# A change to a kernel

A Trainium2 kernel in raw Bass. Each change is traced through the code before it is run; then its result is given, and at the end why.

## The inputs

From the reference program:

~~~python
kernel_name = 'mk_gnn_ffn_d1_gnn_r8_d37eb0'
~~~

The reference program's inputs, by name, type and shape:

~~~text
x: float32 [6250, 256]
src: int32 [100000]
dst: int32 [100000]
L0_gnn_W1: float32 [512, 256]
L0_gnn_g1: float32 [512]
L0_gnn_b1: float32 [512]
L0_gnn_W2: float32 [256, 512]
L0_gnn_g2: float32 [256]
L0_gnn_b2: float32 [256]
L0_ffn_W1: float32 [256, 1024]
L0_ffn_b1: float32 [1024]
L0_ffn_Wg: float32 [1024, 8]
L0_ffn_bg: float32 [8]
L0_ffn_Wd: float32 [8, 1024, 256]
L0_ffn_bd: float32 [8, 256]
~~~

## The kernel

This version passes the check below. Parts that the changes do not touch are left out, as marked.

~~~python
from contextlib import ExitStack
import concourse.bass as bass
from concourse import mybir
F32, F16, I32, F32R = mybir.dt.float32, mybir.dt.float16, mybir.dt.int32, mybir.dt.float32r
I16, U8 = mybir.dt.int16, mybir.dt.uint8
ACT = mybir.ActivationFunctionType
ALU = mybir.AluOpType
AX = mybir.AxisListType
P = 128
N, C, IC, HID, NEXP, NE = 6250, 256, 512, 1024, 8, 100000
EPS = 1e-5
NT = -(-N // P)
NP_ = NT * P
LAST = N - (NT - 1) * P
KC, KI, KH = C // P, IC // P, HID // P
# ... lines 16 to 59 left out
def gnn_ffn_kernel(nc, x, src, dst, w1t, g1, b1, w2t, g2, b2, fw1, fb1, fwg, fbg, fwd, fbd, out, upto=99):
    with ExitStack() as ctx:
# ... lines 62 to 65 left out
        def short_sem(name):
            m.early.append(early.enter_context(nc.semaphore(name)))
# ... lines 68 to 71 left out
        def middle_sem(name):
            m.middle.append(middle.enter_context(nc.semaphore(name)))
# ... lines 74 to 76 left out
        def at(name, off, shape, dt):
            return nc.alloc_sbuf_tensor_at(name, shape, dt, offset=base + off)
        R1, R2, R3, R4, R5 = 0, 52224, 102400, 152576, 177664
        END = 229368 - base
        m.at = at
# ... lines 82 to 92 left out
        m.wd_at, m.rows_at = R1, R1 + 4 * NEXP * KH * C
# ... lines 94 to 96 left out
        m.rows = at("rows", m.rows_at, [P, NT, RW], F32)
        m.w1 = at("fw1_parts", m.ff_at, [P, W1ITEMS, 2, 512], F16)
        m.end = END
        take = Place(m, R5)
# ... lines 101 to 153 left out
        m.sorted_rows = nc.dram_tensor("sorted_rows", [(NEXP + 1) * REG, RW], F32, kind="Internal").ap()
        m.sorted_h = nc.dram_tensor("sorted_h", [NEXP * REG + P, HID], F32, kind="Internal").ap()
# ... lines 156 to 177 left out
class Place:
    def __init__(self, m, start):
        self.m, self.next = m, start
    def __call__(self, name, shape, dt):
        size = mybir.dt.size(dt)
        for n in shape[1:]:
            size *= n
        t = self.m.at(name, self.next, shape, dt)
        self.next += -(-size // 32) * 32
        assert self.next <= self.m.end, (name, self.next - self.m.end)
        return t
# ... lines 189 to 202 left out
def prepare(nc, m, a):
# ... lines 204 to 212 left out
    at = lambda name, off, shape, dt: m.at(name, off, shape, dt)
# ... lines 214 to 218 left out
    take = Place(m, m.r3 + 37632)
# ... lines 220 to 224 left out
    take = Place(m, m.work)
# ... lines 226 to 243 left out
    S = m.short_sem
    s_pad, s_dst, s_src, s_low, s_words, s_packed, s_rows, s_kept = (S("a_" + n) for n in ("pad", "dst", "src", "low", "words", "packed", "rows", "kept"))
    s_const, s_oh, s_hist, s_histS, s_cnt, s_nrow = (S("a_" + n) for n in ("const", "oh", "hist", "histS", "cnt", "nrow"))
# ... lines 247 to 260 left out
    def sync(sp):
# ... lines 262 to 273 left out
        sp.dma_start(m.edge_rows, bass.AP(m.packed.tensor, 0, [[ROW, NROWS], [1, P]])).then_inc(s_rows, 16)
# ... lines 275 to 285 left out
    def scalar(act):
# ... lines 287 to 294 left out
        act.dma_start(m.x[:LAST, NT - 1, :], a.x[(NT - 1) * P:N, :]).then_inc(s_xb, 16)
# ... lines 296 to 318 left out
    def gpsimd(pool):
# ... lines 320 to 337 left out
        def gather(q):
            for i in range(*COUNTS[q]):
                pool.indirect_dma_start(near[:, i, :], None, m.packed.rearrange("(t p) -> t p", p=P),
                                        bass.IndirectOffsetOnAxis(ap=rowi[:, i:i + 1], axis=0)).then_inc(s_near[q], 16)
# ... lines 342 to 353 left out
        for j in range(WJ):
            pool.indirect_dma_start(edges[:, j, :], None, m.edge_rows,
                                    bass.IndirectOffsetOnAxis(ap=wi8[:, j:j + 1], axis=0)).then_inc(s_edges, 16)
# ... lines 357 to 372 left out
        for c in range(NR):
            pool.indirect_dma_start(lrow[:, c, :], None, m.edge_rows,
                                    bass.IndirectOffsetOnAxis(ap=lidx[:, c:c + 1], axis=0)).then_inc(s_lrow, 16)
        pool.wait_ge(s_gsrc, 1)
        pool.wait_ge(s_out, 16 * len(STORES))
    def tensor(pe):
        pe.wait_ge(s_oh, 3)
# ... lines 380 to 427 left out
    def vector(dve):
        link = chain_on(m, dve)
# ... lines 430 to 442 left out
        dve.scalar_tensor_tensor(half_words[:, :, 0], src_i[:, :], 2.0, low_i[:, :], ALU.mult, ALU.subtract).then_inc(s_words, 1)
        dve.wait_ge(s_const, 2)
        wide = lambda k, n: head_f[:, k, :].unsqueeze(2).to_broadcast([HP, NH, n])
        dve.tensor_tensor(oh_l[:, :, :], wide(0, P), m.iota_r[:HP, :].unsqueeze(1).to_broadcast([HP, NH, P]), ALU.is_equal).then_inc(s_oh, 1)
        high = m.iota_k[:HP, 0:NT].unsqueeze(1).to_broadcast([HP, NH, NT])
        dve.tensor_tensor(oh_h[:, :, :], wide(1, NT), high, ALU.is_equal).then_inc(s_oh, 1)
        dve.tensor_tensor(below[:, :, :], wide(1, NT), high, ALU.is_lt).then_inc(s_oh, 1)
# ... lines 450 to 491 left out
        dve.tensor_scalar(wn[:, :], wn[:, :], float(P), None, ALU.is_gt, ALU.add, accum_out=over[:, 0:1]).then_inc(s_over, 1)
# ... lines 493 to 498 left out
        dve.scalar_tensor_tensor(keyw[:, :, :], keyw[:, :, :], float(NT), bytes_of(edges[:, :, :])[:, :, :, 1], ALU.mult, ALU.add).then_inc(s_keyw, 1)
# ... lines 500 to 518 left out
        dve.tensor_scalar(over[:NG, 1:2], b8f[:, :], float(SLOTS), None, ALU.is_gt).then_inc(s_over, 1)
# ... lines 520 to 525 left out
        for i in range(NT):
# ... lines 527 to 536 left out
            dve.scalar_tensor_tensor(m.table1[:, i, C:], m.x[:, i, :], scale[:, i:i + 1], m.table1[:, i, :C],
                                     ALU.mult, ALU.subtract).then_inc(s_lo, 1)
# ... lines 539 to 547 left out
def store_table(sp, m, table, t0, t1, s_out):
    sp.dma_start(m.table_dram[t0 * P:t1 * P, :].rearrange("(t p) c -> p t c", p=P), table[:, t0:t1, :]).then_inc(s_out, 16)
# ... lines 550 to 564 left out
    order, at, extra = [], [], list(range(NBUILT, NG))
# ... lines 566 to 583 left out
def aggregate_tensors(m):
    a = Names()
    take = Place(m, m.work)
# ... lines 587 to 589 left out
    take = Place(m, x_at)
# ... lines 591 to 595 left out
    a.at, a.at_i, a.blk_i = take("x_at", [P, 1], F32), take("x_at_i", [1, 1], I32), take("x_blk_i", [1, 1], I32)
# ... lines 597 to 605 left out
    S = m.sem
    a.s_oh, a.s_build, a.s_adj = S("agg_oh"), S("agg_build"), S("agg_adj")
# ... lines 608 to 617 left out
def convert(m, a, args):
# ... lines 619 to 629 left out
    def load(sp, n):
        what, i = kind(n)
# ... lines 632 to 652 left out
    def store(sp, n):
        what, i = kind(n)
# ... lines 655 to 664 left out
    def high(act, n):
        what, i = kind(n)
# ... lines 667 to 693 left out
    def low(dve, n):
        what, i = kind(n)
# ... lines 696 to 721 left out
def one_hots(dve, m, n):
# ... lines 723 to 731 left out
    last.then_inc(a.s_oh, 1)
def build_group(pe, m, n):
    a, g = m.agg, n % GPB
    pe.wait_ge(a.s_oh, n + 1)
    if n >= 3:
        pe.wait_ge(a.s_adj, n - 2)
    at = 0
# ... lines 739 to 759 left out
def aggregate(nc, m, args, second, table, agg, dis, lead=None):
# ... lines 761 to 779 left out
    def again(eng, before, each, after=None):
# ... lines 781 to 849 left out
            def link(ins):
                ins.then_inc(a.x_init, 1)
                before.n += 1
                dve.wait_ge(a.x_init, before.n)
# ... lines 854 to 876 left out
            def link(ins, n):
                ins.then_inc(a.x_chain, 1)
                dve.wait_ge(a.x_chain, it * CHAIN + n)
# ... lines 880 to 1034 left out
    def p_again(pool):
        def each(it):
            pool.wait_ge(a.x_idx, it * 32 + 32)
            pool.sem_inc(a.x_seen, 1)
            for j in range(XT):
                pool.indirect_dma_start(m.xrows[:, j, :], None, m.table_dram,
                                        bass.IndirectOffsetOnAxis(ap=a.src[:, j:j + 1], axis=0)).then_inc(a.x_gat, 16)
# ... lines 1042 to 1067 left out
    def s_again(sp):
        def each(it):
# ... lines 1070 to 1072 left out
            for to, pad in ((a.src, m.src_pad), (a.dst, m.dst_pad)):
                sp.dma_start(to[:, :], pad[bass.ds(at, XT * P)].rearrange("(p j) -> p j", j=XT)).then_inc(a.x_idx, 16)
# ... lines 1075 to 1106 left out
    def link(ins):
        m.chained += 1
        ins.then_inc(m.s_chain, 1)
        dve.wait_ge(m.s_chain, m.chained)
    return link
def linear(nc, m, a):
    take = Place(m, m.work)
# ... lines 1114 to 1120 left out
    take = Place(m, m.r4)
# ... lines 1122 to 1125 left out
    S = m.middle_sem
# ... lines 1127 to 1155 left out
    with nc.Block(no_gpsimd_drain=True) as block:
# ... lines 1157 to 1167 left out
        def _(pool):
# ... lines 1169 to 1172 left out
            pool.tensor_tensor(w2_lo[:, :, :], raw2[:, :, :], w2_hi[:, :, :].bitcast(F32), ALU.subtract).then_inc(s_w2lo, 1)
# ... lines 1174 to 1177 left out
            pool.tensor_tensor(rs[:, :], ve[:, :], mh[:, :], ALU.pow).then_inc(s_rs, 1)
            def step(i, q, k, n):
# ... lines 1180 to 1184 left out
                pool.tensor_copy(four(h_hi, q), h_all[:, :, :, bass.ds(i * P, P)]).then_inc(s_hhi, 1)
            walk2(pool, step)
        @block.vector
        def _(dve):
# ... lines 1189 to 1191 left out
            def w_low(q):
                f0, f1 = HALVES[q]
                dve.wait_ge(s_whi, q + 1)
                dve.tensor_tensor(w_lo[:, :, f0:f1], raw[:, :, f0:f1], w_hi[:, :, f0:f1].bitcast(F32), ALU.subtract).then_inc(s_wlo, 1)
            def low(s, par):
                dve.wait_ge(s_uhi, s + 1)
                dve.tensor_tensor(u_lo[:, par, :, :], m.agg1[:, :, cols1(s)], u_hi[:, par, :, :].bitcast(F32),
                                  ALU.subtract).then_inc(s_ulo, 1)
# ... lines 1200 to 1214 left out
            dve.scalar_tensor_tensor(bnd[:, :], bnd[:, :], float(N) ** 0.5 + 1.0, babs[:, :], ALU.mult, ALU.add).then_inc(s_bnd, 1)
# ... lines 1216 to 1226 left out
            dve.tensor_tensor(m.aff_b1[:, :], m.bn_b1[:, :], tmp[:, :], ALU.subtract).then_inc(s_aff, 1)
            link(dve.tensor_scalar(one[:, 1:2], one[:, 0:1], 1e-6, 1.0 / 32768.0, ALU.max, ALU.mult))
            link(dve.reciprocal(one[:, 2:3], one[:, 1:2]))
            dve.tensor_scalar(one[:, 3:4].bitcast(I32), one[:, 2:3].bitcast(I32), 0x7F800000, None, ALU.bitwise_and).then_inc(s_sc, 1)
# ... lines 1231 to 1234 left out
            def split(i, q, n):
# ... lines 1236 to 1238 left out
                dve.tensor_tensor(four(h_lo, q), h_all[:, :, :, bass.ds(i * P, P)], four(h_hi, q).bitcast(F32), ALU.subtract).then_inc(s_split, 1)
            def table_low(i, bank):
                dve.wait_ge(s_thi, i + 1)
                dve.scalar_tensor_tensor(m.table2[:, bass.ds(i, 1), C:].rearrange("p a c -> p (a c)"), m.ps[:, bank, 0:C],
                                         m.dis2[:, bass.ds(i, 1)], m.table2[:, bass.ds(i, 1), :C].rearrange("p a c -> p (a c)"),
                                         ALU.mult, ALU.subtract).then_inc(s_tlo, 1)
# ... lines 1245 to 1253 left out
        def _(act):
# ... lines 1255 to 1284 left out
            def table_high(i, bank):
                act.wait_ge(s_mm2, i + (1 + 2))
                act.activation(m.table2[:, bass.ds(i, 1), :C].rearrange("p a c -> p (a c)"), m.ps[:, bank, 0:C], ACT.Copy,
                               scale=m.dis2[:, bass.ds(i, 1)]).then_inc(s_thi, 1)
# ... lines 1289 to 1336 left out
def finish_gnn(nc, m, a):
# ... lines 1338 to 1341 left out
    take = Place(m, m.work)
# ... lines 1343 to 1347 left out
    S = m.sem
    s_ve, s_mh, s_rs, s_aff, s_v, s_sum = (S("g_" + n) for n in ("ve", "mh", "rs", "aff", "v", "sum"))
# ... lines 1350 to 1356 left out
    assert take.next <= m.work + 6144
    def sync(sp):
        def load(q):
# ... lines 1360 to 1363 left out
            else:
                sp.dma_start(xr[:LAST, at, :], a.x[t0 * P:N, :]).then_inc(s_in[q % RG], 16)
# ... lines 1366 to 1368 left out
        for q in range(len(groups) - RG):
            sp.wait_ge(s_x1, done[q])
            load(q + RG)
            if q == 3:
                sp.dma_start(gw.wg_raw[:, :, :], a.fwg.rearrange("(k p) e -> p k e", p=P)).then_inc(gw.s_par, 16)
                sp.dma_start(gw.bg[:, :], bass.AP(a.fbg.tensor, 0, [[0, P], [1, NEXP]])).then_inc(gw.s_par, 16)
        sp.dma_start(m.w1[:, :, :, :].rearrange("p n h c -> p n (h c)"), m.w1_dram.rearrange("n p f -> p n f")).then_inc(gw.s_w1, 16)
        sp.wait_ge(s_h, len(pairs))
    def gpsimd(pool, beside):
# ... lines 1378 to 1380 left out
        pool.tensor_tensor(rs2[:, :], ve2[:, :], mh[:, :KC], ALU.pow).then_inc(s_rs, 1)
        for q, (t0, k) in enumerate(groups):
            t = slice(t0, t0 + k)
            pool.wait_ge(s_ve3, q + 1)
            pool.tensor_tensor(rs3[:, t], ve3[:, t], mh[:, t], ALU.pow).then_inc(s_rs3, 1)
            if q in beside:
                beside[q]()
    def vector(dve, beside):
        link = chain_on(m, dve)
# ... lines 1390 to 1397 left out
        dve.tensor_tensor(b2[:, :], m.bn_b2[:, :], tmp[:, :], ALU.subtract).then_inc(s_aff, 1)
        def residual(g):
# ... lines 1400 to 1404 left out
            dve.scalar_tensor_tensor(m.rows[:, t0:t0 + k, 0:C], m.ps[:, g % 4, 0:k * C].rearrange("p (t c) -> p t c", c=C), 0.0,
                                     xr[:, at:at + k, :], ALU.max, ALU.add).then_inc(s_x1, 1)
        def stats(g):
# ... lines 1408 to 1410 left out
            for i in range(t0, t0 + k):
                dve.bn_stats(st3[:, i, :], m.rows[:, i, 0:C]).then_inc(s_sum, 1)
            if t0 + k == sum(groups[q]):
# ... lines 1414 to 1420 left out
        def logit_weights():
# ... lines 1422 to 1424 left out
            dve.tensor_tensor(gw.wg[:, :, NEXP:], gw.wg_raw[:, :, :], gw.wg[:, :, 0:NEXP], ALU.subtract).then_inc(s_wg, 1)
# ... lines 1426 to 1443 left out
        dve.reciprocal(m.rows[:, :, C + 1], rs3[:, :])
        dve.tensor_copy(m.rows[:, :, C + 2], mv3[:, :, 0])
    def scalar(act, beside):
# ... lines 1447 to 1452 left out
        def normalise(q):
            t0, k = groups[q]
            act.wait_ge(s_shift3, q + 1)
            for i in range(t0, t0 + k):
                act.activation(m.rows[:, i, 0:C], m.rows[:, i, 0:C], ACT.Identity, bias=shift3[:, i:i + 1], scale=rs3[:, i:i + 1]).then_inc(m.s_normed, 1)
# ... lines 1458 to 1491 left out
def ffn_bounds(m, a):
    raw = m.at("w1f_abs", m.r1 + 20480, [P, KC, HID], F32)
    take = Place(m, m.r1 + 28672)
    wg_abs, babs = take("wg_abs", [P, KH, NEXP], F32), take("babs", [P, KH], F32)
    S = m.short_sem
# ... lines 1497 to 1509 left out
        link = chain_on(m, dve)
# ... lines 1511 to 1521 left out
def ffn_powers(m):
# ... lines 1523 to 1532 left out
    def on_vector(dve, stage):
        link = chain_on(m, dve)
        def power(out, bound):
            link(dve.tensor_scalar(out, bound, 1e-6, 1.0 / 32768.0, ALU.max, ALU.mult))
            link(dve.reciprocal(out, out))
            link(dve.tensor_scalar(out.bitcast(I32), out.bitcast(I32), 0x7F800000, None, ALU.bitwise_and))
        def inverse(out, x):
            link(dve.tensor_scalar(out.bitcast(I32), x.bitcast(I32), -1.0, float(254 << 23), ALU.mult, ALU.add))
# ... lines 1541 to 1548 left out
        elif stage == 1:
# ... lines 1550 to 1566 left out
QT, HFR, HRING = 4, 4, 6
# ... lines 1568 to 1571 left out
REG = 6400
MAXT = 56
assert MAXT * P >= N + NEXP * (P - 1) - P + 1 and REG >= NP_ + P
RW = C + 4
NQ = -(-NT // QT)
NPAIR = -(-NT // 2)
CHUNKS = NQ * KH
def gate_weights(m):
    g = Names()
    take = Place(m, m.work + 6144)
# ... lines 1582 to 1586 left out
def gate(nc, m, a, lead):
    rows = m.rows
    wg, bg = m.gw.wg, m.gw.bg
    take = Place(m, m.gw.next)
    tri, ones16 = take("tri", [P, P], F16), take("ones16", [P, P], F16)
    prio, run = take("prio", [P, NEXP], F32), take("run", [P, NEXP], F32)
    mx = take("mx", [P, QT], F32)
    now, powers = take("now", [P, QT, NEXP], F32), take("powers", [P, QT, NEXP], F32)
    total = take("total", [P, QT], F32)
# ... lines 1596 to 1602 stand in the diff
    limit, after, mine = take("limit", [64, NEXP], F32), take("after", [64, NEXP], F32), take("mine", [64, NEXP], F32)
    before, most, table = take("before", [64, 1], F32), take("most", [64, 1], F32), take("table", [64, 2], F32)
    within, twice, spread = take("within", [64, 1], F32), take("twice", [64, 1], F32), take("spread", [64, 64], F32)
# ... lines 1606 to 1618 stand in the diff
    s_aturn, s_dturn, s_hscat = S("q_aturn"), S("q_dturn"), S("q_hscat")
    (s_const, s_oh, s_rk, s_slot, s_scat, s_init, s_choose, s_place, s_lgfree, s_now, s_pow, s_prob, s_padded, s_table, s_tableT) = (S("i_" + n) for n in (
        "const", "oh", "rk", "slot", "scat", "init", "choose", "place", "lgfree", "now", "pow", "prob", "padded", "table", "tableT"))
    m.s_wd, m.s_tab, m.s_bdp, m.s_again = S("i_wd"), S("i_tab"), S("i_bdp"), S("i_again")
    m.s_rows = S("i_rows")
    s_bd0, s_bd, s_sel = S("i_bd0"), S("i_bd"), S("i_sel")
    LB, XB, TURN, RANKS = (3, 5), 4, 6, 256
    tiles = lambda i: min(QT, NT - QT * i)
    pair_tiles = lambda p: min(2, NT - 2 * p)
    highs_by_act = lambda c: sum(n % KH not in POOL_HIGH for n in range(c))
    turns_by_act = lambda c: sum(n % KH in ACT_TURNED for n in range(c))
    logit_bank = lambda i: LB[i % 2]
    rank_cols = lambda j: slice(RANKS + j * NEXP, RANKS + (j + 1) * NEXP)
    def blank(eng, at):
        eng.dma_start(m.sorted_h[at, :].rearrange("p (b c) -> p b c", c=C),
                      prow[:, 0:C].unsqueeze(1).to_broadcast([P, HID // C, C])).then_inc(s_padded, 16)
        eng.dma_start(m.sorted_rows[at, :], prow[:, :]).then_inc(s_padded, 16)
# ... lines 1636 to 1638 left out
    def pair_bank(p):
        bank = 7 if p == 1 else XB
        return m.ps[:, bank, :].rearrange("p (k n) -> p k n", k=KC)[:, :, 0:pair_tiles(p) * P]
    def wait_turned(eng, c):
        if c:
# ... lines 1644 to 1655 stand in the diff
        @block.sync
        def _(sp):
            lead.sync(sp)
            sp.wait_ge(s_const, 8)
            for e in range(NEXP + 1):
                blank(sp, slice(e * REG, e * REG + P))
            sp.wait_ge(s_bd0, 1)
            for half in range(2):
                sp.dma_start(bd[32 * half:32 * half + NEXP, :], a.fbd).then_inc(s_bd, 16)
            for e in range(0, NEXP, 2):
                n = KH // 2
                sp.dma_start(m.wd[:, e:e + 2, :, :, :, :].rearrange("p e k h t c -> p (e k) (h t c)"),
                             m.wd_dram[e * n:(e + 2) * n, :, :].rearrange("n p f -> p n f")).then_inc(m.s_wd, 16)
            sp.wait_ge(s_hscat, 16 * NT)
            sp.wait_ge(s_scat, 16 * NT)
            sp.sem_inc(m.s_rows, 1)
            sp.wait_ge(m.s_tab, 1)
            x_sync(sp)
        @block.gpsimd
        def _(pool):
            pool.iota(rows[:, :, C].bitcast(I32), [[P, NT]], base=0, channel_multiplier=1).then_inc(s_const, 1)
            pool.memset(tri[:, :], 1.0).then_inc(s_init, 1)
            pool.memset(prow[:, :], 0.0).then_inc(s_init, 1)
            pool.memset(valid[:, :], 1.0).then_inc(s_init, 1)
            pool.memset(sums[:, :, :], 0.0).then_inc(s_init, 1)
            pool.wait_ge(s_init, 4)
            pool.affine_select(out=tri[:, :], in_=tri[:, :], compare_op=ALU.is_ge, fill=0.0,
                               base=-1, pattern=[[1, P]], channel_multiplier=-1).then_inc(s_const, 1)
            pool.affine_select(out=valid[:, :], in_=valid[:, :], compare_op=ALU.is_ge, fill=0.0,
                               base=LAST - 1, pattern=[[0, 1]], channel_multiplier=-1).then_inc(s_const, 1)
            pool.iota(prow[:, C:C + 1].bitcast(I32), [[0, 1]], base=N, channel_multiplier=0).then_inc(s_const, 1)
            pool.iota(prio[:, :], [[-1, NEXP]], base=NEXP, channel_multiplier=0, allow_small_or_imprecise_dtypes=True).then_inc(s_const, 1)
            for t in (run, m.reg_base):
                pool.iota(t[:, :], [[REG, NEXP]], base=0, channel_multiplier=0, allow_small_or_imprecise_dtypes=True).then_inc(s_const, 1)
            for t in (tv, lane):
# ... lines 1691 to 1697 left out
                                   base=-32 * half, pattern=[[-1, NEXP]], channel_multiplier=1).then_inc(s_sel, 1)
            def high(c):
                i, h = divmod(c, KH)
                wide = tiles(i) * P
                pool.wait_ge(s_gelu, c + 1)
# ... lines 1703 to 1717 stand in the diff
                    if i < NQ:
                        high(KH * i + h)
                if i == 1:
# ... lines 1721 to 1729 stand in the diff
        @block.tensor
        def _(pe):
            def transpose(p):
                pe.wait_ge(m.s_normed, min(2 * p + 2, NT))
                if p >= 2:
                    pe.wait_ge(s_xt, p)
                bank = 7 if p == 1 else XB
                for j in range(pair_tiles(p)):
                    for k in range(KC):
                        last = pe.transpose(m.ps[:, bank, k * 2 * P + j * P:k * 2 * P + (j + 1) * P],
                                            rows[:, 2 * p + j, k * P:(k + 1) * P], m.id32[:, :])
                last.then_inc(s_tr, 1)
            def hidden(c):
                i, h = divmod(c, KH)
                wide = tiles(i) * P
# ... lines 1745 to 1754 left out
            def turn_and_logits(c):
# ... lines 1756 to 1759 left out
                if h == 0 and i >= 2:
                    pe.wait_ge(s_lgfree, i - 1)
                    pe.wait_ge(s_slot, i - 1)
                for j in range(tiles(i)):
                    for n, part in enumerate((h_hi, h_lo)):
                        tokens = part[:, c % HRING, j * P:(j + 1) * P]
                        pe.matmul(m.ps[:, TURN + c % 2, j * P:(j + 1) * P], tokens, m.id16[:, :], start=n == 0, stop=n == 1)
                        last = pe.matmul(m.ps[:, logit_bank(i), 16 * j:16 * j + 16], tokens, wg[:, h, :],
                                         start=h == 0 and j == 0 and n == 0, stop=h == KH - 1 and j == tiles(i) - 1 and n == 1)
                last.then_inc(s_mix, 1)
            def ranks(i):
                n, par = tiles(i), i % 2
                pe.wait_ge(s_oh, i + 1)
                if i >= 1:
                    pe.wait_ge(s_slot, i)
                for j in range(n):
                    pe.matmul(m.ps[:, logit_bank(i), rank_cols(j)], tri[:, :], oh[:, par, j, :], start=True, stop=j == 0)
                    for b in range(j):
                        pe.matmul(m.ps[:, logit_bank(i), rank_cols(j)], ones16[:, :], oh[:, par, b, :], start=False, stop=b == j - 1)
                for j in range(n):
                    last = pe.matmul(m.ps[:, logit_bank(i), rank_cols(QT)], ones16[:, :], oh[:, par, j, :],
                                     start=j == 0, stop=j == n - 1)
                last.then_inc(s_rk, 1)
            lead.tensor(pe, {16: lambda: transpose(0), 18: lambda: transpose(1)})
            pe.wait_ge(s_const, 9)
            for c in range(CHUNKS + 6):
                i, h = divmod(c, KH)
                if c < CHUNKS:
                    hidden(c)
                if h in (0, 4) and 2 * i + 2 + h // 4 < NPAIR:
# ... lines 1790 to 1796 stand in the diff
                last = pe.transpose(m.ps[0:1, XB, 64 * k:64 * k + 64], table[:, k:k + 1], m.id32[0:64, 0:64])
            last.then_inc(s_tableT, 1)
            pe.wait_ge(s_table, 2)
            pe.matmul(m.ps[:, XB, 0:64], m.ones[0:64, :], spread[:, :], start=True, stop=True).then_inc(s_tableT, 1)
            x_tensor(pe)
        @block.scalar
        def _(act):
# ... lines 1804 to 1808 left out
            def gelu(c):
                i, h = divmod(c, KH)
                wide = tiles(i) * P
# ... lines 1812 to 1816 left out
            def high(c):
                i, h = divmod(c, KH)
                wide = tiles(i) * P
# ... lines 1820 to 1825 left out
            def keep_turned(c):
# ... lines 1827 to 1831 left out
                act.activation(to, from_, ACT.Copy).then_inc(s_aturn, 1)
            def power(i):
                n = tiles(i)
                act.wait_ge(s_now, i + 1)
                if i >= 1:
                    act.wait_ge(s_prob, i)
                act.activation(powers[:, 0:n, :], now[:, 0:n, :], ACT.Tanh, scale=0.5).then_inc(s_pow, 1)
# ... lines 1839 to 1842 left out
            for c in range(CHUNKS + KH):
# ... lines 1844 to 1850 left out
                if h == 5 and 0 <= i - 1 < NQ:
                    power(i - 1)
                if LATER <= c < CHUNKS + LATER:
                    keep_turned(c - LATER)
            x_scalar(act)
        @block.vector
# ... lines 1857 to 1862 stand in the diff
            def low(c):
                i, h = divmod(c, KH)
                wide = tiles(i) * P
                if h in POOL_HIGH:
                    dve.wait_ge(s_phigh, c + 1 - highs_by_act(c + 1))
# ... lines 1868 to 1871 left out
                dve.scalar_tensor_tensor(h_lo[:, c % HRING, 0:wide], hf[:, c % HFR, 0:wide], m.beta[:, h:h + 1], h_hi[:, c % HRING, 0:wide],
                                         ALU.mult, ALU.subtract).then_inc(s_low, 1)
            def keep_turned(c):
# ... lines 1875 to 1879 left out
                dve.tensor_copy(to, from_).then_inc(s_dturn, 1)
            def choose(i):
                n, par = tiles(i), i % 2
                t = slice(0, n)
                def lk(ins, k):
                    ins.then_inc(s_choose, 1)
                    dve.wait_ge(s_choose, i * 7 + k)
                dve.wait_ge(s_mix, KH * (i + 1))
                if i >= 1:
                    dve.wait_ge(s_pow, i)
                ps = m.ps[:, logit_bank(i), 0:16 * n].rearrange("p (t e) -> p t e", e=16)
                l = now[:, t, :]
# ... lines 1892 to 1894 left out
                lk(dve.tensor_tensor(l, l, mx[:, t].unsqueeze(2).to_broadcast([P, n, NEXP]), ALU.subtract), 4)
                dve.sem_inc(s_lgfree, 1)
                dve.sem_inc(s_now, 1)
# ... lines 1898 to 1900 left out
                if n == 1:
                    link(dve.tensor_scalar(ohf[:, par, 0, :], ohf[:, par, 0, :], valid[:, 0:1], None, ALU.mult))
                dve.tensor_copy(oh[:, par, t, :], ohf[:, par, t, :]).then_inc(s_oh, 1)
            def place(i):
                n, par = tiles(i), i % 2
                t = slice(0, n)
                def lk(ins, k):
                    ins.then_inc(s_place, 1)
                    dve.wait_ge(s_place, i * 4 + k)
                dve.wait_ge(s_rk, i + 1)
                lk(dve.tensor_tensor(rk[:, t, :], m.ps[:, logit_bank(i), RANKS:RANKS + NEXP * n].rearrange("p (t e) -> p t e", e=NEXP),
                                     run[:, :].unsqueeze(1).to_broadcast([P, n, NEXP]), ALU.add), 1)
# ... lines 1913 to 1918 stand in the diff
                t = slice(0, n)
                dve.wait_ge(s_pow, i + 1)
                link(dve.tensor_scalar(powers[:, t, :], powers[:, t, :], -1.0, 1.0, ALU.mult, ALU.add))
                link(dve.reciprocal(powers[:, t, :], powers[:, t, :]))
                link(dve.tensor_reduce(total[:, t], powers[:, t, :], AX.X, ALU.add))
                link(dve.tensor_scalar(total[:, t], total[:, t], 2.0, -float(NEXP), ALU.mult, ALU.add))
                link(dve.reciprocal(total[:, t], total[:, t]))
                dve.tensor_scalar(rows[:, QT * i:QT * i + n, C + 3], total[:, t], m.inv_g[:, 0:1], None, ALU.mult).then_inc(s_prob, 1)
            def tile_table():
                ends = slice(4, 4 + NEXP)
                every = slice(0, 64)
                link(dve.scalar_tensor_tensor(count_i[:, :], run[every, :], float(P - 1), m.reg_base[every, :], ALU.add, ALU.subtract))
                dve.scalar_tensor_tensor(limit[:, :], run[every, :], -float(P), m.reg_base[every, :], ALU.add, ALU.subtract)
# ... lines 1932 to 1940 left out
                link(dve.tensor_scalar(after[:, :], sums[:, 0, ends], tv[:, 0:1], None, ALU.is_le, ALU.add, accum_out=table[:, 1:2]))
                dve.tensor_scalar(limit[:, :], limit[:, :], 0.0, None, ALU.max)
                link(dve.tensor_tensor(after[:, :], after[:, :], count[:, :], ALU.mult))
                dve.tensor_scalar(mine[:, :], m.iota_k[every, 0:NEXP], table[:, 1:2], None, ALU.is_equal)
# ... lines 1945 to 1947 left out
                link(dve.tensor_tensor(before[:, :], tv[:, :], before[:, :], ALU.subtract))
                link(dve.tensor_scalar(within[:, :], before[:, :], float(P), most[:, 0:1], ALU.mult, ALU.min))
                link(dve.scalar_tensor_tensor(table[:, 0:1], table[:, 1:2], float(REG), within[:, :], ALU.mult, ALU.add))
                dve.tensor_scalar(table[:, 1:2], table[:, 1:2], float(NEXP - 1), None, ALU.min).then_inc(s_table, 1)
                dve.wait_ge(s_tableT, 1)
                dve.tensor_copy(m.tile_tab[0:1, :, :].rearrange("p a t -> p (a t)"), m.ps[0:1, XB, 0:128]).then_inc(m.s_tab, 1)
                link(dve.scalar_tensor_tensor(twice[:, :], before[:, :], float(P), within[:, :], ALU.mult, ALU.subtract))
                dve.tensor_scalar(spread[:, :], m.id32[every, 0:64], twice[:, 0:1], None, ALU.mult).then_inc(s_table, 1)
                dve.wait_ge(s_tableT, 2)
                dve.tensor_scalar(m.again[:, :], m.ps[:, XB, 0:64], lane[:, 0:1], float(NP_), ALU.is_gt, ALU.mult).then_inc(m.s_again, 1)
            def bias_parts():
                dve.wait_ge(s_bd, 32)
                dve.wait_ge(s_sel, 3)
                link(dve.tensor_scalar(g_up[:, :].bitcast(I32), m.inv_g[0:64, :].bitcast(I32), -1.0, float(254 << 23), ALU.mult, ALU.add))
                link(dve.tensor_scalar(bd_parts[:, :], bd[:, :], g_up[:, 0:1], None, ALU.mult))
# ... lines 1963 to 1969 stand in the diff
            def first():
                for p in range(2):
# ... lines 1972 to 1977 stand in the diff
                if c < CHUNKS:
                    low(c)
                if h == 3 and 2 * i + 3 < NPAIR:
                    xt_low(2 * i + 3)
                if h == 7 and 2 * i + 4 < NPAIR:
                    xt_low(2 * i + 4)
                if 2 <= c < CHUNKS + 2:
# ... lines 1985 to 1993 stand in the diff
            tile_table()
            x_vector(dve)
# ... lines 1996 to 2005 stand in the diff
    h_hi, h_lo = take("h16_hi", [P, HB, KH, P], F16), take("h16_lo", [P, HB, KH, P], F16)
    assert take.next <= m.r5 + 9120
    S = m.sem
    s_turn, s_high, s_low, s_down, s_part, s_out, s_used = (S("j_" + n) for n in ("turn", "high", "low", "down", "part", "out", "used"))
    s_token = S("j_token")
    s_row = [S(f"j_row{q}") for q in range(BODY)]
    s_kept = [S(f"j_kept{q}") for q in range(BODY)]
    s_st = [S(f"j_st{q}") for q in range(HB)]
    def walk(eng, step):
        with eng.Fori(0, MAXT // BODY - 1) as k:
            for q in range(BODY):
                step(BODY * k + q, q, k, None)
        k = MAXT // BODY - 1
        for q in range(BODY):
            step(BODY * k + q, q, k, BODY * k + q)
    def by_chunk(t):
        return t.rearrange("p b k w -> p k b w")
    def sync(sp):
        for i in range(MAXT):
            q = i % BODY
            at = sp.value_load(m.tile_row[0:1, i:i + 1], min_val=0, max_val=NEXP * REG)
            if i >= BODY:
                sp.wait_ge(s_turn, i - BODY + 1)
            from_ = m.sorted_h[bass.ds(at, P), :].rearrange("(b t) (h w) -> h t b w", t=32, h=4)
            for h in range(4):
                sp.dma_start(kept[32 * h:32 * h + 32, q, :].rearrange("p (b w) -> p b w", b=4), from_[h]).then_inc(s_kept[q], 16)
    def gpsimd(pool):
        pool.sem_inc(s_out, HB)
        pool.sem_inc(s_used, BODY)
        pool.wait_ge(m.s_again, 1)
        for i in range(MAXT):
            q = i % BODY
            pool.wait_ge(s_row[q], 16 * (i // BODY + 1))
            if i >= HB:
                pool.wait_ge(s_st[q % HB], 16 * (i // HB))
                pool.sem_inc(s_used, 1)
            pool.tensor_tensor(token[:, q:q + 1], r[:, q, C:C + 1].bitcast(I32), m.again[:, i:i + 1], ALU.add).then_inc(s_token, 1)
            pool.wait_ge(s_part, i + (HB + 1))
            pool.tensor_tensor(outt[:, q % HB, :], part[:, q % HB, :], x1t[:, q % HB, :], ALU.add).then_inc(s_out, 1)
            pool.wait_ge(s_out, i + (HB + 1))
            pool.wait_ge(s_token, i + 1)
            pool.indirect_dma_start(a.out, bass.IndirectOffsetOnAxis(ap=token[:, q:q + 1], axis=0),
                                    outt[:, q % HB, :], None, bounds_check=N - 1, oob_is_err=False).then_inc(s_st[q % HB], 16)
        for s in s_st:
            pool.wait_ge(s, 16 * (MAXT // HB))
    def tensor(pe):
        pe.sem_inc(s_down, HB)
# ... lines 2053 to 2055 left out
        def step(i, q, k, n):
            e = pe.value_load(m.tile_exp[0:1, bass.ds(i, 1)], min_val=0, max_val=NEXP - 1)
            w = m.wd[:, bass.ds(e, 1), :, :, :, :].rearrange("p a k h t c -> p (a k) h t c")
            acc = m.ps[:, q % HB, 0:C]
            pe.wait_ge(s_part, i + 1)
            pe.matmul(acc, m.ones_r[:, :], m.bd_rows[:, bass.ds(e, 1), :].rearrange("p a c -> p (a c)"), start=True, stop=False)
            pe.wait_ge(s_low, i + (HB + 1))
            for c in range(KH):
                for h, half in ((h_hi, 0), (h_hi, 1), (h_lo, 0)):
                    last = pe.matmul(acc, h[:, q % HB, c, :], w[:, c // 2, half, c % 2, :], start=False, stop=h is h_lo and c == KH - 1)
            last.then_inc(s_down, 1)
        walk(pe, step)
    def scalar(act):
        act.sem_inc(s_part, HB)
        act.wait_ge(m.s_tab, 1)
        act.wait_ge(m.s_rows, 1)
        def load_row(i, q):
            at = act.value_load(m.tile_row[0:1, bass.ds(i, 1)], min_val=0, max_val=NEXP * REG)
            act.wait_ge(s_used, i + 1)
            act.dma_start(r[:, q, :], m.sorted_rows[bass.ds(at, P), :]).then_inc(s_row[q], 16)
        def high(i, q):
            act.wait_ge(s_turn, i + 1)
            act.wait_ge(s_down, i + 1)
            act.activation(h_hi[:, q % HB, :, :].rearrange("p k (b w) -> p k b w", b=4), by_chunk(back[:, q % HB, :, :, :]), ACT.Copy).then_inc(s_high, 1)
        def step(i, q, k, n):
            if n is None or n + 2 < MAXT:
                high(i + 2, (q + 2) % BODY)
            if n is None or n + 4 < MAXT:
                load_row(i + 4, (q + 4) % BODY)
            act.wait_ge(s_row[q], k * 16 + 16)
            act.wait_ge(s_out, i + 1)
            act.activation(x1t[:, q % HB, :], r[:, q, 0:C], ACT.Identity, bias=r[:, q, C + 2:C + 3], scale=r[:, q, C + 1:C + 2])
            act.wait_ge(s_down, i + (HB + 1))
            act.activation(part[:, q % HB, :], m.ps[:, q % HB, 0:C], ACT.Copy, scale=r[:, q, C + 3:C + 4]).then_inc(s_part, 1)
# ... lines 2090 to 2094 left out
    def vector(dve):
        dve.sem_inc(s_low, HB)
        def turn(i, q, uses):
            dve.wait_ge(s_kept[q], uses)
            dve.wait_ge(s_low, i + 1)
            dve.transpose(back[:, q % HB, :, :, :].rearrange("p b k w -> p (b k w)"), kept[:, q, :]).then_inc(s_turn, 1)
        def step(i, q, k, n):
            if n is None or n + 2 < MAXT:
                turn(i + 2, (q + 2) % BODY, k * 64 + 64 * ((q + 2) // BODY + 1))
            dve.wait_ge(s_high, i + 1)
            dve.wait_ge(s_down, i + 1)
            dve.tensor_tensor(h_lo[:, q % HB, :, :].rearrange("p k (b w) -> p k b w", b=4), by_chunk(back[:, q % HB, :, :, :]),
                              h_hi[:, q % HB, :, :].rearrange("p k (b w) -> p k b w", b=4), ALU.subtract).then_inc(s_low, 1)
# ... lines 2108 to 2132 left out
~~~

## The check

Each version is built for the chip and then run in the instruction-level simulator with its race detector on. The run must end, and the outputs must be finite and agree with the reference within bounds. A version can fail by a data race, a semaphore race, a deadlock, NaN or inf, wrong values, a read of memory that it has not written, or a refusal by the build. The simulator fills memory that was never written with NaN and refuses most reads of bytes that still belong to an earlier tile.

## Change 1, to the kernel above

~~~diff
--- before.py
+++ after.py
@@ -1596,7 +1596,7 @@
     sc, best = take("sc", [P, QT, NEXP], F32), take("best", [P, QT], F32)
     oh, ohf = take("oh", [P, 2, QT, NEXP], F16), take("ohf", [P, 2, QT, NEXP], F32)
     rk, slotf, slot = take("rk", [P, QT, NEXP], F32), take("slotf", [P, QT], F32), take("slot", [P, NT], I32)
-    valid = take("valid", [P, 1], F32)
+    valid, aside = take("valid", [P, 1], F32), take("aside", [P, 1], F32)
     prow = take("prow", [P, RW], F32)
     tv, count_i, count = take("tv", [64, 1], F32), take("count_i", [64, NEXP], I32), take("count", [64, NEXP], F32)
     sums = take("sums", [64, 2, 4 + NEXP], F32)
@@ -1606,13 +1606,17 @@
     m.again, lane = take("again", [P, 64], I32), take("lane", [P, 1], F32)
     bd, bd_parts, own = take("bd", [64, C], F32), take("bd_parts", [64, C], F32R), take("own", [64, NEXP], F32)
     m.ones_r, g_up = take("ones_r", [64, P], F32R), take("g_up", [64, 1], F32)
-    m.bd_rows = m.at("bd_rows", m.rows_at, [64, NEXP, C], F32R)
+    m.bd_rows = m.at("bd_rows", m.rows_at + 16 * RW * 4, [64, NEXP, C], F32R)
     take = Place(m, m.ff_at + 8192)
     xt_hi, xt_lo = take("q_xt_hi", [P, 2, KC, QT * P], F16), take("q_xt_lo", [P, 2, KC, QT * P], F16)
     hf = take("q_hf", [P, HFR, QT * P], F32)
     h_hi, h_lo = take("q_h16_hi", [P, HRING, QT * P], F16), take("q_h16_lo", [P, HRING, QT * P], F16)
-    turned = take("turned", [P, 2, QT, 4, KH, 32], F32)
+    turned = [take(f"turned{n}", [P, QT, 4, KH, 32], F32) for n in range(2)]
     assert take.next <= m.r5 + 9120
+    turned.append(m.at("turned2", m.rows_at, [P, QT, 4, KH, 32], F32))
+    LENT = 16
+    assert LENT * RW * 4 >= 4 * QT * HID
+    buffer_of = [0, 1, 0, 1, 0, 2, 1, 0, 2, 1, 0, 2, 1]
     S = m.sem
     s_tr, s_xthi, s_xt, s_up, s_gelu, s_ahigh, s_phigh, s_low, s_mix = (S("q_" + n) for n in (
         "tr", "xthi", "xt", "up", "gelu", "ahigh", "phigh", "low", "mix"))
@@ -1644,12 +1648,15 @@
             eng.wait_ge(s_aturn, turns_by_act(c))
             eng.wait_ge(s_dturn, c - turns_by_act(c))
     def room_turned(eng, i):
-        if i >= 2:
-            eng.wait_ge(s_hscat, 16 * QT * (i - 1))
+        held = [n for n in range(i) if buffer_of[n] == buffer_of[i]]
+        if held:
+            eng.wait_ge(s_hscat, 16 * QT * (held[-1] + 1))
+        elif buffer_of[i] == 2:
+            eng.wait_ge(s_scat, 16 * LENT)
     def turned_views(c):
         i, h = divmod(c, KH)
         n = tiles(i)
-        return (turned[:, i % 2, 0:n, :, h, :],
+        return (turned[buffer_of[i]][:, 0:n, :, h, :],
                 m.ps[:, TURN + c % 2, 0:n * P].rearrange("p (j b w) -> p j b w", b=4, w=32))
     x_sync, x_gpsimd, x_tensor, x_scalar, x_vector = experts(nc, m, a)
     with nc.Block(no_gpsimd_drain=True) as block:
@@ -1703,15 +1710,17 @@
                 if c >= HRING:
                     pool.wait_ge(s_mix, c - HRING + 1)
                 pool.tensor_scalar(h_hi[:, c % HRING, 0:wide], hf[:, c % HFR, 0:wide], m.beta[:, h:h + 1], None, ALU.mult).then_inc(s_phigh, 1)
-            def scatter(i, what, s_done):
+            def scatter_turned(i):
                 pool.wait_ge(s_slot, i + 1)
                 for j in range(tiles(i)):
+                    pool.indirect_dma_start(m.sorted_h, bass.IndirectOffsetOnAxis(ap=slot[:, QT * i + j:QT * i + j + 1], axis=0),
+                                            turned[buffer_of[i]][:, j, :, :, :].rearrange("p b k w -> p (b k w)"), None).then_inc(s_hscat, 16)
+            def scatter_rows(i):
+                pool.wait_ge(s_prob, i + 1)
+                for j in range(tiles(i)):
                     t = QT * i + j
-                    n = P if t < NT - 1 else LAST
-                    pool.indirect_dma_start(m.sorted_h if what is turned else m.sorted_rows,
-                                            bass.IndirectOffsetOnAxis(ap=slot[:n, t:t + 1], axis=0),
-                                            turned[:n, i % 2, j, :, :, :].rearrange("p b k w -> p (b k w)") if what is turned else rows[:n, t, :],
-                                            None).then_inc(s_done, 16)
+                    pool.indirect_dma_start(m.sorted_rows, bass.IndirectOffsetOnAxis(ap=slot[:, t:t + 1], axis=0),
+                                            rows[:, t, :], None).then_inc(s_scat, 16)
             lead.gpsimd(pool, {})
             for i in range(NQ + 1):
                 for h in POOL_HIGH:
@@ -1721,9 +1730,8 @@
                     pool.wait_ge(s_padded, 32 * (NEXP + 1))
                 if i >= 1:
                     wait_turned(pool, KH * i)
-                    scatter(i - 1, turned, s_hscat)
-                    pool.wait_ge(s_prob, i)
-                    scatter(i - 1, rows, s_scat)
+                    scatter_turned(i - 1)
+                    scatter_rows(i - 1)
             pool.wait_ge(s_hscat, 16 * NT)
             pool.wait_ge(s_scat, 16 * NT)
             x_gpsimd(pool)
@@ -1790,7 +1798,7 @@
                     transpose(2 * i + 2 + h // 4)
                 if LATER <= c < CHUNKS + LATER:
                     turn_and_logits(c - LATER)
-                if h == 5 and 0 <= i - 1 < NQ:
+                if h == 4 and 0 <= i - 1 < NQ:
                     ranks(i - 1)
             pe.wait_ge(s_table, 1)
             for k in range(2):
@@ -1857,6 +1865,10 @@
         def _(dve):
             link = chain_on(m, dve)
             link(dve.memset(ones16[:, :], 1.0))
+            def spare_slots():
+                link(dve.tensor_scalar(aside[:, :], lane[:, :], float(NEXP * REG), None, ALU.add))
+                link(dve.tensor_tensor(slotf[:, 0:1], aside[:, :], valid[:, :], ALU.mult))
+                link(dve.tensor_tensor(aside[:, :], aside[:, :], slotf[:, 0:1], ALU.subtract))
             def xt_low(p):
                 dve.wait_ge(s_xthi, p + 1)
                 dve.tensor_tensor(xt_lo[pair_cols(p)], pair_bank(p), xt_hi[pair_cols(p)], ALU.subtract).then_inc(s_xt, 1)
@@ -1913,6 +1925,8 @@
                 lk(dve.tensor_tensor(rk[:, t, :], rk[:, t, :], ohf[:, par, t, :], ALU.mult), 2)
                 lk(dve.tensor_tensor(run[:, :], run[:, :], m.ps[:, logit_bank(i), rank_cols(QT)], ALU.add), 3)
                 lk(dve.tensor_reduce(slotf[:, t], rk[:, t, :], AX.X, ALU.add), 4)
+                if n == 1:
+                    link(dve.tensor_tensor(slotf[:, t], slotf[:, t], aside[:, :], ALU.add))
                 dve.tensor_copy(slot[:, QT * i:QT * i + n], slotf[:, t]).then_inc(s_slot, 1)
             def probability(i):
                 n = tiles(i)
@@ -1963,7 +1977,7 @@
                 lower = slice(32, 32 + NEXP)
                 link(dve.scalar_tensor_tensor(bd_parts[lower, :], bd[lower, :], g_up[lower, 0:1], bd_parts[lower, :].bitcast(F32),
                                               ALU.mult, ALU.subtract))
-                dve.wait_ge(s_scat, 16 * 2 * QT)
+                dve.wait_ge(s_scat, 16 * 6 * QT)
                 dve.tensor_tensor(m.bd_rows[:, :, :], bd_parts[:, :].bitcast(F32).unsqueeze(1).to_broadcast([64, NEXP, C]),
                                   own[:, :].unsqueeze(2).to_broadcast([64, NEXP, C]), ALU.mult).then_inc(m.s_bdp, 1)
                 dve.tensor_copy(m.ones_r[:, :], m.ones[0:64, :]).then_inc(m.s_bdp, 1)
@@ -1972,6 +1986,7 @@
                     xt_low(p)
             lead.vector(dve, {22: first})
             dve.wait_ge(s_const, 9)
+            spare_slots()
             xt_low(2)
             for c in range(CHUNKS + 7):
                 i, h = divmod(c, KH)
@@ -1985,9 +2000,9 @@
                     keep_turned(c - 2)
                 if h == 1 and 0 <= i - 1 < NQ:
                     choose(i - 1)
-                if h == 4 and 0 <= i - 1 < NQ:
+                if h == 3 and 0 <= i - 1 < NQ:
                     place(i - 1)
-                if c == 7 * KH + 3:
+                if c == 8 * KH + 5:
                     bias_parts()
                 if h == 6 and 0 <= i - 1:
                     probability(i - 1)
@@ -1996,10 +2011,12 @@
 BODY = 8
 HB = BODY // 2
 def experts(nc, m, a):
-    take = Place(m, m.rows_at + 4 * NEXP * C)
+    back = m.at("back", m.rows_at, [P, HB, 4, KH, 32], F32)
+    assert 4 * HB * HID <= 16 * RW * 4
+    take = Place(m, m.rows_at + 24 * RW * 4)
     r = take("in_rows", [P, BODY, RW], F32)
     x1t, part, outt = (take(n, [P, HB, C], F32) for n in ("x1_rows", "part_rows", "out_rows"))
-    back, token = take("back", [P, HB, 4, KH, 32], F32), take("token", [P, BODY], I32)
+    token = take("token", [P, BODY], I32)
     assert take.next <= m.ff_at
     take = Place(m, m.ff_at + 8192)
     kept = take("kept", [P, BODY, HID], F32)
~~~

### Trace

1. The diff in order.
 - `aside`, [P,1] F32, joins the gate's pool.
 - `bd_rows` moves to `rows_at + 16*RW*4`.
 - `turned` becomes two tiles plus a third, `turned2`, at `rows_at`. `LENT` and `buffer_of` are new.
 - `room_turned` and `turned_views` use `buffer_of`; semaphores `s_hscat` and `s_scat`.
 - `scatter` becomes `scatter_turned` and `scatter_rows`, always on 128 partitions.
 - PE `ranks` moves from h==5 to h==4 (banks 3 and 5).
 - DVE gains `spare_slots`; `place` adds `aside` when n == 1 and moves from h==4 to h==3.
 - `bias_parts` moves to c == 69 with `s_scat` at 16*24.
 - `experts` puts `back` at `rows_at` and starts its pool at `rows_at + 24*RW*4`.

2. Sizes. NT = 49, LAST = 106, NQ = 13, CHUNKS = 104, RW*4 = 1040 bytes, and `rows` is 50960 bytes. One turned buffer is 4*4*8*32*4 = 16384 bytes, and LENT*1040 = 16640, so the assert holds. `turned0` and `turned1` together equal the old 32768, so `m.r5 + 9120` is met as before. `bd_rows` spans 16640 to 24832, below 24*1040 = 24960. `back` spans 0 to 16384. The experts' pool runs 24960 + 8320 + 3*4096 + 32 = 45600, inside the 50960 of `rows`. `rows` and `m.w1` (at `ff_at`) are both live in `finish_gnn`, so `ff_at` must lie above `rows`; the assert holds. `aside` adds 32 bytes; the pool's total cannot be formed.

3. Can `turned2` overwrite rows still needed? It covers tiles 0 to 15. Group 5 is the first in buffer 2; `held` is empty, so `eng.wait_ge(s_scat, 16 * LENT)` waits 256, which is sixteen row scatters, groups 0 to 3. `probability` writes column C+3 of those tiles before `s_prob`, which `scatter_rows` waits for. PE transposes of those tiles feed hidden chunks up to 31, whose logits and slots precede scatter 3. Could increments of a later DMA fill the 256? The Trainium skill's DMA page warns of exactly this for DMAs sharing a semaphore. Group 4's rows need `s_prob` 5, from DVE c=46, but DVE's own wait falls at or after c=42 (`keep_turned(c - 2)` of chunk 40), earlier in its stream. For ACT, `power(4)` comes at c=45 and its turned copies at 40+LATER or later; LATER's value is left out. For LATER below 5 and a copy of chunk 40, ACT's wait also precedes group 4. DVE's side is closed outright; ACT's rests on the left-out lines.

4. Reuse of the buffers. Last holders: i=2→0, 3→1, 4→2, 6→3, 7→4, 8→5, 9→6, 10→7, 11→8, 12→9. The wait is 64*(held+1), with four tiles in every group up to 11. For i=4 it is 192, as before; for i=8 it is 384, where the old wait was 448. Each wait is no later than the old one and covers the last reader of its own buffer. The list has 13 entries, one for each group. All closed.

5. Can the new wait for group 5 hang? `scatter_rows(3)` is issued in Pool's iteration 4, after Pool's highs among chunks 32 to 39, `wait_turned(32)`, `s_slot` 4 (DVE c=35) and `s_prob` 4 (DVE c=38, after ACT's power at c=37). ACT reaches the new wait at 40+LATER or later, DVE at 42 or later. Every prerequisite is earlier in each stream. No cycle.

6. PE `ranks(i-1)` at c=8i+4 and `place(i-1)` at DVE c=8i+3. Does DVE wait for a PE that waits for DVE? `place` needs `s_rk` from PE's 8i+4, after hidden(8i+4), transpose(2i+3) and turn(8i+4-LATER). The transpose needs `s_xt` 2i+3, from xt_low(2i+2) at DVE 8i-1. The turn needs lows up to 8i+4-LATER, already done when LATER is at least 1. Where 2i+3 < NPAIR, DVE at h==3 already waits for that PE step, since `xt_low(2i + 3)` needs transpose(2i+3). So this direction closes.

7. The other direction: `ranks` waits `s_oh`, set by `choose(i-1)` at DVE 8i+1, which needs `s_mix` 8i, that is turn(8i-1) at PE 8i-1+LATER. It must be issued no later than 8i+4, so LATER must be at most 5; at 6 the PE would block itself. LATER's line is left out. `range(CHUNKS + 6)` permits up to 6, but it is already explained by the old ranks(12) at c=109, so it gives no evidence for 6. This stays conditional, with a chance of a cycle.

8. PSUM. `ranks(i-1)` uses `start=True` in the bank of group i-1, after that group's logits and after `s_oh`, so `choose` has finished reading. Logits of group i+1 wait for `s_slot` i. PE writes and DVE reads of one bank stay ordered.

9. The last tile. `spare_slots`: aside = lane + 51200, then slotf = aside*valid, then aside - slotf; every step goes through `link`, so same-engine reads are waited for. `valid` is the third `s_const`; tv and lane would be the eighth and ninth, matching `dve.wait_ge(s_const, 9)`, although their lines are left out. `lane` is the partition index by its use in `m.again`. For partitions 106 to 127, aside is 51306 to 51327; elsewhere 0. fp32 is exact there. In `place(12)`, ohf was multiplied by `valid`, so the sum is 0 and the slot becomes the spare row. `lk` step 4 waits before the add, and `link` waits before the copy.

10. Are those rows in bounds? `sorted_h` has 51328 rows, the last 51327; `sorted_rows` has 57600. In bounds, and all distinct. The same rows were written by `blank` for e=8; Pool waits `s_padded` 288 = 9*32 at i == 1, so the write order is fixed.

11. Who reads them? Surplus expert tiles at row 51200, with `within` 0 because `mine` is all zero for an expert index of 8. Their tokens were N; now some are t*128+p = 6250 to 6271, all at least N, so `bounds_check=N - 1, oob_is_err=False` drops them. Are the source bytes written? `rows[:, 48]` is written by `residual`, the normalisation, the iota, C+1, C+2 and C+3 on all 128 partitions; turned views write all partitions too. Whether `xr` beyond LAST is filled is in left-out lines, but DVE's `residual` already reads `xr` on all 128 partitions in the passing kernel.

12. `bias_parts` at c=69 waits for 384, that is tiles 0 to 23, covering `bd_rows` exactly. `scatter_rows(5)` is issued in Pool iteration 6 after `s_prob` 6 (DVE c=54); no cycle. Group 6 rows (prob at c=62) may be in flight, so counts could mix; the Trainium skill warns of this on silicon. Each scatter comes from the one Pool queue, and the excess would need a lag of fifteen chunks. Unlikely.

13. Experts. `back` is written by DVE after `s_kept`, whose DMAs SP issues after `s_hscat` and `s_scat` reach 784, the full totals. So buffer 2's last scatter (group 11) has ended. `r` is loaded after `m.s_rows`; `x1t`, `part`, `outt` and `token` follow `s_row`. `back`, `bd_rows` and the pool do not overlap. Clean.

14. Weighing. No certain fault appears. The riskiest new access is the turned copy of group 5 into rows 0 to 15, closed by `eng.wait_ge(s_scat, 16 * LENT)`. The leading residual risk is a deadlock if LATER is 6; next, a race on shared DMA counts. The forecast is a pass.

Verdict before the run: it passes the check (chance of passing: 82 in 100).

### Result

The version failed with a semaphore race.

~~~text
SemaphoreRace: DVE (I-27426) waits for semaphore $201 q_hscat >= 320, which can be met by Pool (I-18819) (incremented it to 272), Pool (I-18822) (incremented it to 288), Pool (I-18825) (incremented it to 304), Pool (I-18828) (incremented it to 320) and also by Pool (I-18850) (incremented it to 336), Pool (I-18853) (incremented it to 352), Pool (I-18856) (incremented it to 368), Pool (I-18859) (incremented it to 384): on hardware the wait may pass after either.
~~~

## Trying a fix

The wait for 320 is DVE's in `room_turned` for group 7: `buffer_of` gives `held[-1]` = 4, so 64*5. Pool's 272 to 320 are group 4's scatters, its 336 to 384 group 5's. Group 5 needs only `s_slot` 6, set by `place` at c = 51, while DVE waits at c = 58, and nothing orders it after group 4's completion. A mix of both can make 320. The old wait was 384. Step 4 checked only the last reader. The same slip threatens later reuses, and `s_scat` at 384 in `bias_parts`: group 6's rows may start after c = 62, before c = 69. Pool must see earlier groups complete before issuing the next. That keeps the relaxed reuse waits and needs no further semaphore; restoring the old counts would waste the third buffer.

~~~diff
--- before.py
+++ after.py
@@ -1712,4 +1712,6 @@
                 pool.tensor_scalar(h_hi[:, c % HRING, 0:wide], hf[:, c % HFR, 0:wide], m.beta[:, h:h + 1], None, ALU.mult).then_inc(s_phigh, 1)
             def scatter_turned(i):
+                if i >= 1:
+                    pool.wait_ge(s_hscat, 16 * QT * i)
                 pool.wait_ge(s_slot, i + 1)
                 for j in range(tiles(i)):
@@ -1717,4 +1719,6 @@
                                             turned[buffer_of[i]][:, j, :, :, :].rearrange("p b k w -> p (b k w)"), None).then_inc(s_hscat, 16)
             def scatter_rows(i):
+                if i >= 1:
+                    pool.wait_ge(s_scat, 16 * QT * i)
                 pool.wait_ge(s_prob, i + 1)
                 for j in range(tiles(i)):
~~~

Each added wait asks for every increment issued so far on its semaphore, so no other can meet it: 64 per group, 768 before group 12. Later scatters then follow the increments that DVE and ACT count, which closes all reuse waits and `bias_parts`. The awaited DMAs were already issued and wait for no engine, so no cycle arises, and no space changes. The left-out `LATER` line and a hidden fault in the overlaid `rows` remain as the smaller risk. Chance of passing: 85 in 100.

The patched version passed the check.

The run confirms a race-free order in the simulator; the patched version was not run on a chip. The fault is cured with more order than needed: consecutive groups' scatters no longer overlap on either semaphore, and neither added wait was tested alone. "Group 5 needs only `s_slot` 6" is false: `wait_turned(pool, KH * i)` also precedes it.

## Why change 1 failed

The deciding rule is that an increment a wait did not count is safe when it is ordered after the wait or after the increments that the wait counted. The Trainium skill's DMA page warns that a later DMA's engine completions can fill an earlier one's count.

Before the change the wait covered groups up to i-2, and group i-1's scatter needed `place(i-1)` at DVE c=8i+4, likely after DVE's wait around 8i+2; the lines of the turned copies are left out.

By that page a chip can be harmed: the wait may pass while group 4's DMA still reads `turned0`, which DVE then overwrites.

The trace in hindsight. Step 4 went wrong: "Each wait is no later than the old one and covers the last reader of its own buffer." It took the lower target as safe. Its own figures, 384 against the old 448 for group 8, leave out group 6, whose `place` stands at DVE c=59, before the wait for chunk 64 at c=66 or later.

Step 12 saw the same hazard on `s_scat` and closed with "Unlikely", though a long lag does not answer the rule that the step itself cited. The patched version orders group 6's row scatters after those of group 5 through Pool's own wait, so the target of 384 can stand. Before the change the analogous wait for 128 was likely protected by DVE's earlier `s_hscat` waits, since later full counts on the same engines follow the row scatters' increments; this is inferred.

Step 14 ranked a shared-count race below a deadlock that rested on an unseen constant.

To carry over. When a change lowers or resets a wait's target, or moves the wait, on a semaphore shared by several DMAs, check whether a DMA beyond that target can already be issued before the wait. If it can, and nothing orders it after the counted DMAs have completed, nor do the waiter's earlier waits already cover those DMAs, the count does not show which DMA has landed, however early the needed one was issued.
